# A change to a kernel

A Trainium2 kernel in raw Bass. Each change is traced through the code before it is run; then its result is given, and at the end why.

## The inputs

From the reference program:

~~~python
kernel_name = 'mk_flamingo_gated_d2_seqx_r8_30edf2'
~~~

The reference program's inputs, by name, type and shape:

~~~text
x: float32 [8, 256, 256]
ctx_1024: float32 [8, 64, 128]
g_xattn: float32 [2]
g_ffn: float32 [2]
L0_xattn_Wq: float32 [256, 2048]
L0_xattn_Wk: float32 [128, 2048]
L0_xattn_Wv: float32 [128, 2048]
L0_xattn_Wo: float32 [2048, 256]
L0_xattn_gq: float32 [128]
L0_xattn_gk: float32 [128]
L0_ffn_router_weight: float32 [64, 256]
L0_ffn_e_bias: float32 [64]
L0_ffn_w_gate: float32 [64, 256, 88]
L0_ffn_w_up: float32 [64, 256, 88]
L0_ffn_w_down: float32 [64, 88, 256]
L0_ffn_sh_gate: float32 [256, 88]
L0_ffn_sh_up: float32 [256, 88]
L0_ffn_sh_down: float32 [88, 256]
L1_xattn_Wq: float32 [256, 256]
L1_xattn_bq: float32 [256]
L1_xattn_Wk: float32 [128, 256]
L1_xattn_bk: float32 [256]
L1_xattn_Wv: float32 [128, 256]
L1_xattn_bv: float32 [256]
L1_xattn_Wkv_dca: float32 [128, 512]
L1_xattn_bkv_dca: float32 [512]
L1_xattn_qn_w: float32 [16]
L1_xattn_qn_b: float32 [16]
L1_xattn_kn_w: float32 [16]
L1_xattn_kn_b: float32 [16]
L1_xattn_kn_dca_w: float32 [16]
L1_xattn_kn_dca_b: float32 [16]
L1_xattn_Wo: float32 [256, 256]
L1_xattn_bo: float32 [256]
L1_ffn_gate_weight: float32 [8, 256]
L1_ffn_gate_up_weights: float32 [8, 352, 256]
L1_ffn_down_weights: float32 [8, 256, 176]
L1_ffn_shared_gate_up: float32 [704, 256]
L1_ffn_shared_down: float32 [256, 352]
~~~

## The kernel

This version passes the check below. Parts that the changes do not touch are left out, as marked.

~~~python
from contextlib import ExitStack
import concourse.bass as bass
from concourse import mybir
F32 = mybir.dt.float32
F32R = mybir.dt.float32r
I32 = mybir.dt.int32
ACT = mybir.ActivationFunctionType
ALU = mybir.AluOpType
AX = mybir.AxisListType
P = 128
B, SQ, DIM = 8, 256, 256
SKV, CDIM = 64, 128
T = B * SQ
NT = T // P
G = 4
NG = NT // G
C = DIM // P
# ... lines 18 to 28 left out
EPS0 = 1e-5
# ... lines 30 to 35 left out
class RingEnd:
    def __init__(self, ring):
        self.ring, self.base, self.even, self.k = ring, 0, 0, 0
    def at(self, before, each=0, i=0):
        assert each % 2 == 0
        self.base, self.even, self.k = before + each * i, before % 2, 0
# ... lines 42 to 54 left out
    def evacuated(self, eng, back=1):
        eng.wait_ge(self.ring.free, self.base + self.k - back + 1)
    def skip(self, n):
        self.k += n
class Chain:
    def __init__(self, eng, sem):
        self.eng, self.sem, self.base, self.k = eng, sem, 0, 0
    def at(self, base):
        self.base, self.k = base, 0
# ... lines 64 to 67 left out
    def wait(self, k=None):
        self.eng.wait_ge(self.sem, self.base + (self.k if k is None else k))
def flamingo(nc, a, out, stages=4):
    with ExitStack() as ctx:
# ... lines 72 to 105 left out
        before = sb("before", [P, 8, 8])
# ... lines 107 to 290 left out
        Q_PREP, Q_STEP = 4, 20
        S_PREP, S_STEP = 8, 16
        T_PREP, T_STEP = 8, 16
        T_HEADS = 8
        Q2, S2, T2 = Q_STEP * NG, S_PREP + S_STEP * NG, T_STEP * NG
        QR, SR, TR, TRF = 2, 2, 4, 3
        Q3, S3, T3 = Q2 + QR * NG, S2 + SR * NG, T2 + TR * NG + 3
# ... lines 298 to 306 left out
        def _(sp):
# ... lines 308 to 334 left out
            for e in done1.values():
# ... lines 336 to 362 left out
            def next_context(i):
                sp.wait_ge(t_ring.full, T4 + 1 if i is first_group else T4 + TF + TA * (i - 1) + 1)
                sp.dma_start(ctx_rows[:], ctx_d[(i + 1) * P:(i + 2) * P, :] if i is first_group else
                             ctx_d[bass.ds((i + 1) * P, P), :]).then_inc(ctx_loaded, 16)
            first_group = 0
# ... lines 368 to 384 left out
        def _(pool):
# ... lines 386 to 415 left out
            def scatter(i, q):
                pool.wait_ge(y_ready, 4 * i + q + 1)
                for e in range(2):
                    if not (i is first_step and q == 0):
# ... lines 420 to 451 left out
            first_group = 0
            def key_blocks(i):
                pool.wait_ge(t_ring.free, T4 + TA * i + (2 if i is first_group else 4))
# ... lines 455 to 464 left out
        def _(dve):
            qr = q_ring.end()
# ... lines 467 to 492 left out
            def row_stats(i):
                dve.sem_inc(wait_done, 1)
                for j in range(G):
                    ch.add(dve.bn_stats(stats[:, j, :], x[:, G * i + j, :]))
                ch.wait()
                dve.sem_inc(wait_done, 1)
                for j in range(G):
                    ch.add(dve.bn_aggr(mv[:, j, :], stats[:, j, :]))
                ch.wait()
# ... lines 502 to 505 left out
            def row_apply(i):
                for j in range(G):
                    dve.tensor_scalar(xn[:, j, :], x[:, G * i + j, :], mv[:, j, 0:1], rstd[:, j:j + 1],
                                      ALU.subtract, ALU.mult).then_inc(xn_ready, 1)
            def normed(i, eps):
                row_stats(i)
                row_roots(eps)
                row_apply(i)
            NORMED_CHAIN = 2 * G + 1 + ROOT_CHAIN
            def keys_in():
                for g in range(4):
                    dve.tensor_copy(ksb[:, 4 * g:4 * g + 4, :], qr.read(dve)[:].rearrange(
                        "p (h d) -> p h d", h=4)).then_inc(q_ring.free, 1)
            def key_squares(par):
                ksq = raw[:, par, 0:2, :].rearrange("p j (h d) -> p (j h) d", d=D0)
                qr.evacuated(dve)
# ... lines 522 to 526 left out
            def key_scale():
                ch.add(dve.tensor_scalar(kstat[:, 0, :], kstat[:, 0, :], 1.0 / D0, EPS0, ALU.mult, ALU.add))
# ... lines 529 to 533 left out
            def residual(m, j, i=None, gate=0, one_bank=False):
                dve.wait_ge(o_full, G * m + j + 1)
                i = m if i is None else i
# ... lines 537 to 543 left out
            def softmax_pieces(i, par):
# ... lines 545 to 553 left out
                def shift(j):
                    dve.tensor_tensor(tile(j), tile(j), over(small[:, j, 0, 0:H0]), ALU.subtract).then_inc(shifted, 1)
                def sums(j):
                    dve.wait_ge(exp_done, G * i + j + 1)
                    dve.sem_inc(wait_done, 1)
                    ch.add(dve.tensor_reduce(small[:, j, 1, 0:H0], tile(j), AX.X, ALU.add))
                    ch.wait()
                    ch.add(dve.reciprocal(small[:, j, 1, 0:H0], small[:, j, 1, 0:H0]))
                    ch.wait()
                def divide(j, before):
                    if before is not None:
                        dve.wait_ge(t_ring.full, before)
                    dve.tensor_tensor(prob.rearrange("p (h k) -> p h k", h=H0), tile(j),
                                      over(small[:, j, 1, 0:H0]), ALU.mult).then_inc(attn_ready, 1)
                return by_norm, maximum, shift, sums, divide
            dve.wait_ge(x_loaded, 16)
            normed(0, EPS0)
            keys_in()
            dve.wait_ge(gqk_loaded, 32)
            dve.scalar_tensor_tensor(out=gscale[:], in0=gqk[:, 0:1], scalar=float(D0) ** -0.5,
                                     in1=gqk[:, 1:2], op0=ALU.mult, op1=ALU.mult).then_inc(gqk_ready, 1)
            key_squares(1)
            key_scale()
            assert ch.k == PREP_CHAIN
            def split_tokens(i):
                dve.wait_ge(xnT_rounded, i + 1)
                dve.tensor_tensor(xnT_rest[:], xnT[:], xnT_top[:], ALU.subtract).then_inc(xnT_ready, 1)
            split_tokens(0)
            for g in range(4):
                dve.wait_ge(wq_rounded, g + 1)
                w = slice(512 * g, 512 * (g + 1))
                dve.tensor_tensor(wq_lo[:, :, w], wq[:, :, w], wq_hi[:, :, w], ALU.subtract).then_inc(wq_split, 1)
            def step(i, first_, last):
                qr.at(Q_PREP, Q_STEP, i)
                ch.at(PREP_CHAIN + STEP_CHAIN * i - (0 if first_ else SOFT_CHAIN))
                by_norm, maximum, shift, sums, divide = softmax_pieces(i - 1, (i + 1) % 2)
                t0 = T_PREP + T_STEP * i - T_HEADS + (0 if last else 2)
                def out(j):
                    residual(i - 1, j, one_bank=True)
                pieces = {0: (by_norm, 0, maximum, 0), 1: (shift, 0, by_norm, 1), 2: (maximum, 1, shift, 1),
                          3: (sums, 0), 4: (divide, 0), 5: (sums, 1), 6: (divide, 1, by_norm, 2),
                          7: (maximum, 2, shift, 2, out, 0), 8: (by_norm, 3, maximum, 3), 9: (sums, 2),
                          10: (divide, 2, out, 1), 11: (shift, 3), 13: (sums, 3), 14: (divide, 3, out, 2)}
                if not first_:
                    dve.wait_ge(s_ring.free, S_PREP + S_STEP * (i - 1) + 8)
                for h in range(H0):
                    dve.tensor_copy(qT[:, h % 3, :], qr.read(dve)[:]).then_inc(q_ring.free, 1)
                    if not first_:
                        run = pieces.get(h, ())
                        for piece, j in zip(run[0::2], run[1::2]):
                            if piece is divide:
# ... lines 605 to 622 stand in the diff
                if not last:
                    key_scale()
# ... lines 625 to 630 stand in the diff
            step(0, True, False)
# ... lines 632 to 638 stand in the diff
                for half in range(2):
                    dve.wait_ge(s_ring.free, S2 + SR * i + half + 1)
                    h = slice(half * 2 * P, (half + 1) * 2 * P)
                    at = sh_h[:, i, h]
                    dve.tensor_tensor(at, sh_g[:, h], qr.read(dve)[0:I0, 0:2 * P],
                                      ALU.mult).then_inc(q_ring.free, 1)
            dve.wait_ge(s_ring.free, S_PREP + S_STEP * (NG - 1) + 8)
            by_norm, maximum, shift, sums, divide = softmax_pieces(NG - 1, (NG - 1) % 2)
            T_LAST = T2 - T_HEADS + TRF
            for j in range(G):
                by_norm(j)
                maximum(j)
                shift(j)
                if j:
                    sums(j - 1)
# ... lines 654 to 661 stand in the diff
            def tiles(v, n=E0):
                return v.rearrange("p (j e) -> p j e", j=G)
            def group_max(dst, v):
                return dve.tensor_reduce(dst, v.rearrange("p (g e) -> p g e", e=8), AX.X, ALU.max)
            def wide(v, n=8):
                return v.unsqueeze(2).to_broadcast([P, v.shape[1], n])
            def by8(v):
                return v.rearrange("p (g e) -> p g e", e=8)
            def rank_below(dst, v, count, t0, t1):
                a0 = v.unsqueeze(2).to_broadcast([P, G, 8, 8])
                a1 = v.unsqueeze(3).to_broadcast([P, G, 8, 8])
                r0, r1 = (t.rearrange("p (j g k) -> p j g k", j=G, g=8) for t in (t0, t1))
                ch.add(dve.tensor_tensor(r0, a0, a1, ALU.is_gt))
                ch.add(dve.tensor_tensor(r1, a0, a1, ALU.is_ge))
                ch.wait()
                ch.add(dve.tensor_tensor(r1, r1, before[:].unsqueeze(1).to_broadcast([P, G, 8, 8]), ALU.mult))
                ch.wait()
                ch.add(dve.tensor_tensor(t0, t0, t1, ALU.max))
                ch.wait()
                ch.add(dve.tensor_reduce(t1[:, 0:8 * G], by8(t0), AX.X, ALU.add))
                ch.wait()
                ch.add(dve.tensor_scalar(dst, t1[:, 0:8 * G], count - 0.5, None, ALU.is_lt))
                ch.wait()
            dve.wait_ge(r_const, 3)
            dve.wait_ge(r_loaded, 64)
            dve.wait_ge(zeroed, 16 * (NA + 1))
            ROUTE_CHAIN = NORMED_CHAIN + 22 + 2 * G
            ROUTE_BASE = PREP_CHAIN + STEP_CHAIN * NG - KEY_CHAIN
            def route(i, last):
                ch.at(ROUTE_BASE + ROUTE_CHAIN * i)
                dve.wait_ge(t_ring.free, T2 - T_HEADS + TRF if i is first_group else T2 + TRF + TR * i - 1)
                if not last:
                    normed(i + 1, EPS0)
                if i is not first_group:
                    shared_product(i)
                if i is first_group:
                    residual(NG - 1, G - 2, one_bank=True)
                sig, sc, eq, oth, msk, rep, t0, t1, sel = [sigs[:, i % 2, :]] + part[1:8] + part[0:1]
                m = part[10]
                m1, cnt, m2, dup, gs, gm = (m[:, 32 * n:32 * n + 32] for n in range(6))
                top, sums = part[11][:, 0:32], part[11][:, 32:32 + G]
                ch.add(dve.tensor_tensor(tiles(sc), tiles(sig), e_bias[:].unsqueeze(1).to_broadcast([P, G, E0]),
                                         ALU.add))
                ch.wait()
                ch.add(group_max(m1, sc))
                ch.wait()
                ch.add(dve.tensor_tensor(by8(eq), by8(sc), wide(m1), ALU.is_equal))
                ch.wait()
                ch.add(dve.tensor_reduce(cnt, by8(eq), AX.X, ALU.add))
                ch.add(dve.scalar_tensor_tensor(out=oth, in0=eq, scalar=-FAR, in1=sc, op0=ALU.mult, op1=ALU.add))
                ch.wait()
                ch.add(group_max(m2, oth))
                ch.add(dve.tensor_scalar(dup, cnt, 1.5, 1.0, ALU.is_ge, ALU.subtract))
                ch.wait()
                ch.add(dve.scalar_tensor_tensor(out=dup, in0=dup, scalar=FAR, in1=m1, op0=ALU.mult, op1=ALU.add))
                ch.wait()
                ch.add(dve.tensor_tensor(m2, m2, dup, ALU.max))
                ch.wait()
                ch.add(dve.tensor_tensor(gs, m1, m2, ALU.add))
                ch.wait()
                rank_below(gm, gs.rearrange("p (j g) -> p j g", j=G), 4, t0, t1)
                ch.add(dve.tensor_tensor(by8(msk), by8(sc), wide(gm), ALU.mult))
                ch.wait()
                dve.sem_inc(wait_done, 1)
                for j in range(G):
                    ch.add(dve.max(top[:, 8 * j:8 * j + 8], tiles(msk)[:, j, :]))
                ch.wait()
                dve.sem_inc(wait_done, 1)
                for j in range(G):
                    ch.add(dve.match_replace(tiles(rep)[:, j, :], top[:, 8 * j:8 * j + 8], tiles(msk)[:, j, :],
                                             -FAR))
                ch.wait()
                ch.add(dve.tensor_tensor(sel, rep, msk, ALU.not_equal))
                ch.wait()
                ch.add(dve.tensor_tensor(t0, sel, sig, ALU.mult))
                ch.wait()
                ch.add(dve.tensor_reduce(sums, tiles(t0), AX.X, ALU.add))
                if i is not first_group:
# ... lines 740 to 745 stand in the diff
                ch.add(dve.tensor_scalar(sums, sums, 1e-20, None, ALU.add))
                ch.wait()
                ch.add(dve.reciprocal(sums, sums))
                ch.wait()
                dve.scalar_tensor_tensor(out=xw[:, i % 2, :, DIM:ROW], in0=tiles(t0), scalar=2.5,
                                         in1=sums.unsqueeze(2).to_broadcast([P, G, E0]), op0=ALU.mult,
                                         op1=ALU.mult).then_inc(rows_ready, 1)
                if i is first_group:
                    residual(NG - 1, G - 1, one_bank=True)
                    dve.wait_ge(o_read, 2 + NT)
                assert last or ch.k == ROUTE_CHAIN
            ch.at(ROUTE_BASE)
            ch.add(dve.memset(keys2, 0.0))
            ch.wait()
            ROUTE_BASE += 1
            first_group = 0
            route(first_group, False)
            for i in range(1, NG - 1):
                route(i, False)
            route(NG - 1, True)
            sl = Chain(dve, slot_chain)
            dve.wait_ge(t_ring.free, T2 + TR * NG)
            def largest(dst, src):
                for r in range(CAP // 8):
                    sl.add(dve.max(dst[:, 8 * r:8 * r + 8], src))
                    sl.wait()
                    if r < CAP // 8 - 1:
                        sl.add(dve.match_replace(src, dst[:, 8 * r:8 * r + 8], src, 0.0))
                        sl.wait()
            largest(cand[:], keyT[:])
            dve.drain().then_inc(slots_ready, 1)
            lr = t_ring.end()
            lr.at(T2 + TR * NG)
            dve.tensor_copy(lists[:], lr.read(dve)[:, 0:2 * E0]).then_inc(t_ring.free, 1)
            lr.evacuated(dve)
            dve.tensor_scalar(taken[:], lists[:, 0:E0], 0.0, None, ALU.is_gt).then_inc(list_step, 1)
            dve.tensor_scalar(keep[:], lr.read(dve)[:, 0:E0], spare[:, 0:1], float(CAP), ALU.add,
                              ALU.is_lt).then_inc(t_ring.free, 1)
            lr.evacuated(dve)
            dve.tensor_tensor(late[:], lists[:, E0:2 * E0], keep[:], ALU.mult).then_inc(list_step, 1)
            dve.tensor_copy(slotsT[:], lr.read(dve)[:, 0:E0]).then_inc(t_ring.free, 1)
            dve.wait_ge(t_ring.free, T3)
            sl.add(dve.tensor_scalar(part[0][:, 0:E0], slotsT[:], -1.0, float(K0 * T), ALU.mult, ALU.add))
            sl.add(dve.tensor_scalar(part[1][:, 0:E0], slotsT[:], 0.0, None, ALU.is_equal))
            sl.wait()
            sl.add(dve.tensor_copy(src_idx[:], part[0][:, 0:E0]))
            sl.add(dve.tensor_tensor(part[1][:, 0:E0], part[1][:, 0:E0], spare[:], ALU.mult))
            sl.wait()
            sl.add(dve.tensor_scalar(src_idx[:], src_idx[:], 3, None, ALU.logical_shift_right))
            sl.wait()
            sl.add(dve.tensor_tensor(dst_idx[:], src_idx[:], part[1][:, 0:E0], ALU.add))
# ... lines 797 to 801 left out
            def experts(i, last):
                qr.at(Q3, 4, i)
                for q in range(4):
# ... lines 805 to 807 left out
                    b = qr.read(dve)
                    dve.tensor_tensor(act_h[:, q % 2, :], act_g[:, q % 2, :], b[0:I0, 0:2 * P],
                                      ALU.mult).then_inc(q_ring.free, 1)
                    if i is not first_step:
# ... lines 812 to 836 left out
            def project_keys(par):
                b = qr.read(dve)[:].rearrange("p (s h d) -> p s h d", s=2, h=H1)
                bias = bkv1[:].rearrange("p (s h d) -> p s h d", s=2, h=H1)
                def values(o, bt, v_):
                    rows = slice(o * SKV, (o + 1) * SKV)
                    return dve.tensor_tensor(
                        v_blocks[rows, par, bt, :, o, :], v_[rows].rearrange("p (q o) d -> p q o d", o=2)[:, :, o, :],
                        bias[rows, 1].rearrange("p (q o) d -> p q o d", o=2)[:, :, o, :], ALU.add)
                for o in range(2):
                    values(o, o, b[:, 1])
                dve.tensor_tensor(qk1[:, G * H1:QK, :], b[:, 0], bias[:, 0], ALU.add).then_inc(q_ring.free, 1)
                b = qr.read(dve)[:, 0:DIM].rearrange("p (h d) -> p h d", h=H1)
                values(0, 1, b)
                values(1, 0, b).then_inc(q_ring.free, 1)
            def project_queries():
                for half in range(2):
                    dve.tensor_tensor(
                        qk1[:, 2 * half * H1:2 * (half + 1) * H1, :].rearrange("p (j h) d -> p j (h d)", j=2),
                        qr.read(dve)[:].rearrange("p (j n) -> p j n", j=2),
# ... lines 856 to 911 left out
            def attention(i, norm, last):
                ch.at(ATT_BASE + FRONT_CHAIN + NORMED_CHAIN + ATT_CHAIN * i)
                qr.at(Q4 + QA, QA, i)
# ... lines 915 to 940 left out
                if not last:
                    row_stats(norm)
                    row_roots(EPS0)
# ... lines 944 to 946 left out
                if not last:
                    row_apply(norm)
# ... lines 949 to 958 left out
            qr.at(Q4)
# ... lines 960 to 984 left out
            normed(0, EPS0)
            add_up(1)
            dve.wait_ge(acc_used, 2 * NA)
            row_stats(1)
            add_up(2)
            project_queries()
            row_roots(EPS0)
            deviation(2, 0, G * H1)
            scale_queries()
            row_apply(1)
# ... lines 995 to 1034 left out
            def products(i, j, before=None):
                for p in range(5):
                    if before is not None and p in (2, 4):
                        split_products(i, before, (0, 1) if p == 2 else (2, 3))
                    dve.wait_ge(s_ring.free, S5 + SM * i + 5 * j + p + 1)
                    b = qr.read(dve)
# ... lines 1041 to 1048 left out
            def mixture(i, last):
                ch.at(MIX_BASE + MIX_CHAIN * i)
                qr.at(Q5, QM, i)
                tr.at(T5 + TMF, TM, i)
                products(i, 0)
                if i is first_mixture:
                    split_down()
                if not last:
                    row_stats(i + 1)
                products(i, 1, 0)
                if not last:
                    row_roots(EPS0)
                residual(3 * NG + i, 0, i, 3)
                if not last:
                    row_apply(i + 1)
# ... lines 1064 to 1087 left out
        def _(act):
            sr, tr, qr = s_ring.end(), t_ring.end(), q_ring.end()
# ... lines 1090 to 1106 left out
            def values_in(p0, p1):
                for p in range(p0, p1):
                    b = sr.read(act)
                    lo = vw[0:SKV, :, p, :]
                    act.activation(lo, b[0:SKV, :].rearrange("p (b n) -> p b n", b=2), ACT.Copy)
                    act.activation(vw[SKV:P, 0, p, :], b[SKV:P, DIM:2 * DIM], ACT.Copy)
                    act.activation(vw[SKV:P, 1, p, :], b[SKV:P, 0:DIM], ACT.Copy).then_inc(s_ring.free, 1)
            def exponential(i, j, par):
                act.wait_ge(shifted, G * i + j + 1)
                v = raw[:, par, j, :]
                act.activation(v, v, ACT.Exp).then_inc(exp_done, 1)
            def attn_out(j):
                for g in range(2):
                    act.activation(attnT[:, j % 2, 4 * g:4 * g + 4, :], tr.read(act)[:].rearrange(
                        "p (h t) -> p h t", h=4), ACT.Copy).then_inc(t_ring.free, 1)
            def tokens_in():
                for c in range(C):
                    b = tr.read(act)
                    act.activation(xnT_top[:, c, :], b[:], ACT.Copy)
                    act.activation(xnT[:, c, :], b[:], ACT.Copy).then_inc(t_ring.free, 1)
                act.drain().then_inc(xnT_rounded, 1)
            def fold_in(half):
                for p in range(4 * half, 4 * half + 4):
                    act.activation(wvo[:, 2 * p:2 * p + 2, :], sr.read(act)[:].rearrange("p (o n) -> p o n", o=2),
                                   ACT.Copy).then_inc(s_ring.free, 1)
            context_in(0)
            tokens_in()
            act.wait_ge(gates_loaded, 32)
            act.activation(gates[:], gates[:], ACT.Tanh).then_inc(gates_ready, 1)
            fold_in(0)
            act.wait_ge(wq_loaded, 16)
            for g in range(4):
                w = slice(512 * g, 512 * (g + 1))
                act.activation(wq_hi[:, :, w], wq[:, :, w], ACT.Copy).then_inc(wq_rounded, 1)
            act.wait_ge(gqk_ready, 1)
            keys_in()
            fold_in(1)
            def step(i, first_, last):
                qr.at(Q_PREP, Q_STEP, i)
                sr.at(S_PREP - (0 if first_ else 4), S_STEP, i)
                tr.at(T_PREP - (0 if first_ else T_HEADS), T_STEP, i)
                def scores_out(pair):
                    b = sr.read(act)
                    act.activation(raw[:, i % 2, :, 2 * pair * SKV:2 * (pair + 1) * SKV],
                                   b[:].rearrange("p (j n) -> p j n", j=G), ACT.Copy).then_inc(s_ring.free, 1)
                exps, outs = {2: 0, 3: 1, 8: 2, 12: 3}, {5: 0, 8: 1, 12: 2, 15: 3}
                for h in range(H0):
                    qr.skip(1)
                    qr.evacuated(act)
                    act.activation(q2_hi[:, h % 3, :], qT[:, h % 3, :], ACT.Square)
                    if not (first_ and h < 2):
                        act.wait_ge(q2_split, H0 * i + h - 1)
                    act.activation(q2[h % 2], qT[:, h % 3, :], ACT.Square).then_inc(q2_ready, 1)
                    if not first_ and h < 2:
                        values_in(4 + 2 * h, 6 + 2 * h)
                    if not last and h == 4:
                        context_in((i + 1) % 2)
                    if not first_ and h in outs:
                        attn_out(outs[h])
                    if not first_ and h in exps:
                        exponential(i - 1, exps[h], (i + 1) % 2)
                    if h >= 3 and h % 2:
                        scores_out((h - 3) // 2)
# ... lines 1170 to 1206 stand in the diff
                    route_front(i + 1)
                rows = slice(half * E0, (half + 1) * E0)
                act.activation(keyT[rows, bass.ds(G * P * (i - half * (NG // 2)), G * P)], tr.read(act)[rows, :],
                               ACT.Copy).then_inc(t_ring.free, 1)
            for i in range(NG):
                route(i, i // (NG // 2), i == NG - 1)
            def transposed(q):
                act.activation(xgT[:, q % 2], tr.read(act)[:].rearrange(
                    "p (e c t) -> p e c t", e=2, c=C), ACT.Copy).then_inc(t_ring.free, 1)
            def experts(i, last):
                tr.at(T3 + 1, 4, i)
                sr.at(S3, 4, i)
                for q in range(4):
                    act.activation(act_g[:, q % 2, :], sr.read(act)[0:I0, 0:2 * P],
                                   ACT.Silu).then_inc(s_ring.free, 1)
                    if not (last and q == 3):
                        transposed(q + 1)
            tr.at(T3)
            transposed(0)
            with act.Fori(0, NQ - 1) as i:
                experts(i, False)
            experts(NQ - 1, True)
            def front(i, alone=False):
                b = tr.read(act)
                for kind, (lo, hi) in enumerate(((0, MAIN), (MAIN, SKV))):
                    dst = ctx1T[:, kind, :].rearrange("p (b k) -> p b k", b=3)
                    src = b[:, 0:P].rearrange("p (b k) -> p b k", b=2)
                    act.activation(dst[:, 0:2, lo:hi], src[:, :, lo:hi], ACT.Copy)
                    ins = act.activation(dst[:, 2, lo:hi], src[:, 0, lo:hi], ACT.Copy)
                ins.then_inc(t_ring.free, 1)
                if not alone:
                    tokens1_in()
            def tokens1_in():
                for c in range(C):
                    act.activation(xnT[:, c, :], tr.read(act)[:], ACT.Copy).then_inc(t_ring.free, 1)
            def squares(i, lo=0, hi=QK):
                act.wait_ge(q_ring.free, Q4 + QA * i + (QA if lo == 0 else 2))
                act.activation(qk1_sq[:, lo:hi, :], qk1[:, lo:hi, :], ACT.Square).then_inc(q1_squared, 1)
            def keys1_in():
                src = tr.read(act)[:, 0:C * P].rearrange("p (n k) -> p n k", k=SKV)
                dst = k1T[:].rearrange("p c (b k) -> p (c b) k", b=2)
                for n, (lo, hi) in enumerate(((0, MAIN), (MAIN, SKV))):
                    ins = act.activation(dst[:, :, lo:hi], src[:, :, lo:hi], ACT.Identity,
                                         scale=norm_cols[:, 2 + 2 * n:3 + 2 * n], bias=norm_cols[:, 3 + 2 * n:4 + 2 * n])
                ins.then_inc(t_ring.free, 1)
            def queries1_in():
                for c in range(C):
                    act.activation(q1T[:, c, :], tr.read(act)[:], ACT.Identity, scale=norm_cols[:, 0:1],
                                   bias=norm_cols[:, 1:2]).then_inc(t_ring.free, 1)
            def scores_in(i):
                for j in range(G):
                    for c in range(C):
                        act.activation(soft[:, j, c * 512:(c + 1) * 512], sr.read(act)[:], ACT.Copy,
# ... lines 1260 to 1272 left out
            def attention(i, last):
                sr.at(S4 + SA, SA, i)
                tr.at(T4 + TF, TA, i)
                def exponential(j):
                    act.wait_ge(shifted, NT + 2 * (G * i + j) + 2)
                    act.activation(soft[:, j, :], soft[:, j, :], ACT.Exp).then_inc(exp_done, 1)
                def attn_out(j):
                    for g in range(2):
                        act.activation(attnT[:, j % 2, 4 * g:4 * g + 4, :], tr.read(act)[:].rearrange(
                            "p (h t) -> p h t", h=4), ACT.Copy).then_inc(t_ring.free, 1)
# ... lines 1283 to 1288 left out
                exponential(0)
                exponential(1)
# ... lines 1291 to 1295 left out
                attn_out(0)
                exponential(2)
                if last:
                    round_weights(0)
                exponential(3)
                if last:
                    round_weights(1)
                attn_out(1)
# ... lines 1304 to 1308 left out
                attn_out(2)
                context_out(1)
                attn_out(3)
# ... lines 1312 to 1324 left out
            sr.at(S4)
# ... lines 1326 to 1336 left out
            def mixture(i, last):
                sr.at(S5, SM, i)
                tr.at(T5 + TMF, TM, i)
                def silu(j, before=None):
                    for p in range(5):
                        if before is not None and p in (2, 4):
                            act_out(before, (0, 1) if p == 2 else (2, 3))
                        b = sr.read(act)
# ... lines 1345 to 1360 left out
                if i is first_mixture:
# ... lines 1362 to 1377 left out
        def _(pe):
            qr, sr, tr = q_ring.end(), s_ring.end(), t_ring.end()
# ... lines 1380 to 1383 left out
            def keys():
                for g in range(4):
                    pe.matmul(qr.fill(pe)[:], ctxK[:], wk[:, 512 * g:512 * (g + 1)],
# ... lines 1387 to 1394 left out
            def fold(half):
# ... lines 1396 to 1398 left out
                for p in range(4 * half, 4 * half + 4):
                    b = sr.fill(pe)
# ... lines 1401 to 1404 left out
            def values(par, p0, p1):
                for p in range(p0, p1):
                    b = sr.fill(pe)
                    for o in range(2):
                        mm = pe.matmul(b[:, o * DIM:(o + 1) * DIM], ctxV[:, par, o * SKV:o * SKV + P],
                                       wvo[:, 2 * p + o, :], start=True, stop=True)
                    mm.then_inc(s_ring.full, 1)
            def transpose_xn(m, settled=True):
                pe.wait_ge(xn_ready, G * (m + 1))
                for c in range(C):
                    b = tr.fill(pe)
                    for j in range(G):
                        mm = pe.transpose(b[:, j * P:(j + 1) * P], xn[:, j, c * P:(c + 1) * P], ident[:])
                    mm.then_inc(t_ring.full, 1)
                if settled:
                    tr.evacuated(pe)
            pe.wait_ge(const_ready, 2)
            context_in(0)
            tr.evacuated(pe)
# ... lines 1424 to 1437 left out
            def output(i, j, later=0):
                tr.evacuated(pe, 1 + later)
                pe.wait_ge(o_read, G * i + j + 2)
                for p in range(8):
                    mm = pe.matmul(o_banks[0][:, 0:DIM], attnT[:, j % 2, p, :], vw[:, j // 2, p, :],
                                   start=(p == 0), stop=(p == 7))
                mm.then_inc(o_full, 1)
            def step(i, first_, last):
                qr.at(Q_PREP, Q_STEP, i)
                sr.at(S_PREP - (0 if first_ else 4), S_STEP, i)
                tr.at(T_PREP - (0 if first_ else T_HEADS), T_STEP, i)
                pe.wait_ge(xnT_ready, i + 1)
                s_bank = [None]
                def scores(h, done):
                    qr.evacuated(pe, done - h)
                    pe.wait_ge(q2_split, H0 * i + h + 1)
                    place = [(h ^ 1) if j >= 2 else h for j in range(G)]
                    for half in range(2):
                        at, row = slice(half * 2 * P, (half + 1) * 2 * P), place[2 * half]
                        for n, v in enumerate((q2_hi, q2_lo)):
                            mm = pe.matmul(n_bank[0:H0, at], band_r[:, H0 - 1 - row:2 * H0 - 1 - row],
                                           v[:, h % 3, at], start=(h == half == n == 0),
                                           stop=(h == H0 - 1 and half == n == 1))
                    if h == H0 - 1:
                        mm.then_inc(q_norm, 1)
                    if h % 2 == 0:
                        s_bank[0] = sr.fill(pe)
                    for j in range(G):
                        at = (2 * j + place[j] % 2) * SKV
                        mm = pe.matmul(s_bank[0][:, at:at + SKV], qT[:, h % 3, j * P:(j + 1) * P],
                                       kT[:, h, (j // 2) * SKV:(j // 2 + 1) * SKV], start=True, stop=True)
                    if h % 2:
                        mm.then_inc(s_ring.full, 1)
                turns, outs = {5: 0, 8: 1, 12: 2, 15: 3}, {6: 0, 9: 1, 13: 2}
                for h in range(H0):
                    b = qr.fill(pe)
                    if first_ and h % 4 == 0:
                        pe.wait_ge(wq_split, h // 4 + 1)
                    terms = [(w, v, c) for c in range(C) for w, v in (
                        (wq_hi, xnT_top), (wq_hi, xnT_rest), (wq_lo, xnT_top))]
                    for n, (w, v, c) in enumerate(terms):
                        mm = pe.matmul(b[:], w[:, c, h * D0:(h + 1) * D0], v[:, c, :],
                                       start=(n == 0), stop=(n == len(terms) - 1))
                    mm.then_inc(q_ring.full, 1)
                    if not first_ and h < 2:
                        values((i - 1) % 2, 4 + 2 * h, 6 + 2 * h)
                    if not last and h == 4:
                        context_in(i + 1)
                    if not first_ and h in turns:
                        transpose_attn(i - 1, turns[h])
                    if not first_ and h in outs:
                        output(i - 1, outs[h])
                    if h >= 2:
                        scores(h - 2, h + 1)
                scores(H0 - 2, H0)
                scores(H0 - 1, H0)
# ... lines 1494 to 1524 stand in the diff
                        for c in range(C):
                            mm = pe.matmul(b[0:I0, 0:2 * P], sh_gu[:, c, o:o + I0],
# ... lines 1527 to 1539 stand in the diff
                    route_front(i + 1)
                pe.wait_ge(key_ready, i + 1)
                b = tr.fill(pe)
                pe.sem_inc(pe_wait_done, 1)
                for j in range(G):
                    mm = pe.transpose(b[:, j * P:(j + 1) * P], keys2[:, j].rearrange("p h e -> p (h e)"), ident[:])
                mm.then_inc(t_ring.full, 1)
            first_group = 0
            route(first_group, False)
            with pe.Fori(1, NG - 1) as i:
                route(i, False)
            route(NG - 1, True)
            tr.at(T2 + TR * NG)
            pe.wait_ge(slots_ready, 1)
            pe.transpose(tr.fill(pe)[:, 0:P], cand[:], ident[:]).then_inc(t_ring.full, 1)
            pe.wait_ge(list_step, 1)
            pe.matmul(tr.fill(pe)[:, 0:E0], ones[:], taken[:], start=True, stop=True).then_inc(t_ring.full, 1)
            pe.wait_ge(list_step, 2)
            pe.wait_ge(reversal_ready, 2)
            b = tr.fill(pe)[:, 0:E0]
            pe.matmul(b, ident[:], lists[:, 0:E0], start=True, stop=False)
            pe.matmul(b, reversal[:], late[:], start=False, stop=True).then_inc(t_ring.full, 1)
            def transpose_rows(i, q):
                pe.wait_ge(xg_loaded[q], 32 * (i + 1))
                b = tr.fill(pe)
                for e in range(2):
                    for c in range(C):
                        at = (2 * e + c) * P
                        mm = pe.transpose(b[:, at:at + P], xg[:, q, e, c * P:(c + 1) * P], ident[:])
                mm.then_inc(t_ring.full, 1)
            def experts(i, last):
                qr.at(Q3, 4, i)
                sr.at(S3, 4, i)
                tr.at(T3 + 1, 4, i)
                for q in range(4):
                    pe.wait_ge(w_loaded[q], 32 * (i + 1))
                    tr.evacuated(pe)
                    for ring, end, o in ((s_ring, sr, 0), (q_ring, qr, I0)):
                        b = end.fill(pe)
                        for e in range(2):
                            for c in range(C):
                                mm = pe.matmul(b[0:I0, e * P:(e + 1) * P], w_gu[:, q, e, c, o:o + I0],
                                               xgT[:, q % 2, e, c, :], start=(c == 0), stop=(c == C - 1))
                        mm.then_inc(ring.full, 1)
                    if not (last and q == 3):
                        transpose_rows(i + (q + 1) // 4, (q + 1) % 4)
                    qr.evacuated(pe)
                    if q < 2:
                        pe.wait_ge(y_ready if i is not first_step else o_read,
                                   4 * i + q - 1 if i is not first_step else 2 + NT)
                    else:
# ... lines 1591 to 1602 left out
            first_group = 0
            def front(i):
                pe.wait_ge(ctx_loaded, 16 * (NG + i + 1))
                pe.transpose(tr.fill(pe)[:, 0:P], ctx_rows[:], ident[:]).then_inc(t_ring.full, 1)
                if i is not first_group:
                    transpose_xn(2 * NG + i)
                else:
                    tr.evacuated(pe)
                    projections(i)
            def projections(i):
                if i is not first_group:
                    tr.evacuated(pe, 5)
                for swapped in range(2):
                    b = qr.fill(pe)[:, 0:DIM] if swapped else qr.fill(pe)[:]
# ... lines 1617 to 1621 left out
            def project_queries():
                for half in range(2):
                    b = qr.fill(pe)
# ... lines 1625 to 1647 left out
            def scores1(i):
                pe.wait_ge(t_ring.free, T4 + TF + TA * i)
                pe.wait_ge(k_blocks_ready, 4 * (i + 1))
                for j in range(G):
                    for c in range(C):
                        pe.matmul(sr.fill(pe)[:], q1T[:, c, j * P:(j + 1) * P],
# ... lines 1654 to 1665 left out
            def attention(i, last):
                qr.at(Q4 + QA, QA, i)
                sr.at(S4 + SA, SA, i)
# ... lines 1669 to 1684 left out
                def contexts(j):
                    tr.evacuated(pe, tr.k - place["a", j] + 1)
# ... lines 1687 to 1693 left out
                def output(j):
                    pe.wait_ge(c1_ready, G * i + j + 1)
                    b = o_banks[j % 2][:, DIM:2 * DIM]
                    for c in range(C):
                        pe.matmul(b, c1T[:, j % 2, c, :], wo1[:, c, :], start=(c == 0), stop=False)
                    pe.matmul(b, ones[0:1, 0:P], bo1[:], start=False, stop=True).then_inc(o_full, 1)
# ... lines 1700 to 1707 left out
                output(0)
                transpose_attn(3)
                output(1)
# ... lines 1711 to 1715 left out
                output(2)
                output(3)
# ... lines 1718 to 1720 left out
            qr.at(Q4)
            sr.at(S4)
# ... lines 1723 to 1742 left out
            def mixture(i, last):
                qr.at(Q5, QM, i)
                sr.at(S5, SM, i)
                tr.at(T5 + TMF, TM, i)
                def gates_ups(j, before=None):
                    for p in range(5):
                        if before is not None and p in (2, 4):
                            turn(before, (0, 1) if p == 2 else (2, 3))
                        for o, (ring, end) in enumerate(((s_ring, sr), (q_ring, qr))):
# ... lines 1752 to 1769 left out
                def down(j):
                    pe.wait_ge(o_read, G * (3 * NG + i) + j + 1)
                    for f in range(FC):
                        n = min(P, W1 - f * P)
                        if f % 4 == 0:
                            tr.evacuated(pe, tr.k - turned[j] + 4 - f // 4)
# ... lines 1776 to 1782 left out
                if i is first_mixture:
# ... lines 1784 to 1788 left out
                if not last:
                    tr.evacuated(pe)
# ... lines 1791 to 1835 left out
~~~

## The check

Each version is built for the chip and then run in the instruction-level simulator with its race detector on. The run must end, and the outputs must be finite and agree with the reference within bounds. A version can fail by a data race, a semaphore race, a deadlock, NaN or inf, wrong values, a read of memory that it has not written, or a refusal by the build. The simulator fills memory that was never written with NaN and refuses most reads of bytes that still belong to an earlier tile. The race detector takes semaphore waits and drains, with what follows from them, as order. Queue order serves between TensorE's matmuls and transposes, except in the row-tile case below; on another engine it does not order a compute instruction's write after an earlier compute instruction's read, whatever the distance. It also counts as data races, when nothing orders them, two engines on one PSUM bank and 32-partition quadrant, reads included; two matmuls from different row tiles of one tiling mode into one bank and quadrant; and two Pool instructions in which different Q7 cores both read or both write the same 16 partitions, the cores being counted from each operand's start partition. A wait on an engine's compute instruction covers its earlier compute instructions. Most reads of SBUF or PSUM bytes last written under another tensor's name are refused, padding included.

## Change 1, to the kernel above

~~~diff
--- before.py
+++ after.py
@@ -605,18 +605,17 @@
                                 divide(j, t0 + 2 * j if j else None)
                             else:
                                 piece(j)
-                    if h == 12 and not last:
-                        row_stats(i + 1)
-                    if h == 15 and not last:
+                    if h == 12:
+                        row_stats(0 if last else i + 1)
+                    if h == 15:
                         row_roots(EPS0)
-                if not last:
-                    row_apply(i + 1)
+                row_apply(0 if last else i + 1)
                 dve.wait_ge(q_norm, 2 * i + 1)
                 dve.tensor_copy(n_rows[:], n_bank[0:H0, :]).then_inc(n_copied, 1)
                 if not last:
                     keys_in()
                     key_squares((i + 1) % 2)
-                if not first_:
+                if not (first_ or last):
                     out(3)
                 dve.wait_ge(q_norm, 2 * i + 2)
                 ch.add(dve.tensor_scalar(qvar[:], n_bank[:, 0:G * H0], 1.0 / D0, EPS0, ALU.mult, ALU.add))
@@ -625,6 +624,8 @@
                     split_tokens(i + 1)
                 ch.wait()
                 inverse_root(rq[:], qvar[:], G * H0)
+                if last:
+                    out(3)
                 assert first_ or last or ch.k == STEP_CHAIN, (ch.k, STEP_CHAIN)
             dve.wait_ge(gates_ready, 1)
             dve.wait_ge(x_rest_loaded, 16)
@@ -632,7 +633,6 @@
             with dve.Fori(1, NG - 1) as i:
                 step(i, False, False)
             step(NG - 1, False, True)
-            normed(0, EPS0)
             first_group = 0
             def shared_product(i):
                 qr.at(Q2, QR, i)
@@ -654,8 +654,6 @@
                     divide(j - 1, T_LAST + 2 * (j - 1) if j > 1 else None)
                 if j > 1:
                     residual(NG - 1, j - 2, one_bank=True)
-                if j == 2:
-                    shared_product(0)
             sums(G - 1)
             divide(G - 1, T_LAST + 2 * (G - 1))
             dve.drain().then_inc(done1["dve"], 1)
@@ -740,6 +738,8 @@
                     dve.wait_ge(t_ring.free, T2 + TRF + TR * i)
                 dve.tensor_tensor(keys2[:, :, i // (NG // 2), :], tiles(sel), key_base[:, G * i:G * (i + 1)].unsqueeze(
                     2).to_broadcast([P, G, E0]), ALU.mult).then_inc(key_ready, 1)
+                if i is first_group:
+                    shared_product(i)
                 ch.wait()
                 if i > 1:
                     dve.wait_ge(table_stored[i % 2], 16 * (i // 2))
@@ -1170,37 +1170,47 @@
                 scores_out(H0 // 2 - 1)
                 if not last:
                     tokens_in()
-                values_in(0, 8 if last else 4)
-                if not last:
+                if not last:
+                    values_in(0, 4)
                     keys_in()
             step(0, True, False)
             with act.Fori(1, NG - 1) as i:
                 step(i, False, False)
             step(NG - 1, False, True)
-            def route_front(i):
-                sr.at(S2, SR, i)
+            def rows_in(i):
                 for c in range(C):
                     act.activation(xnT[:, c, :], tr.read(act)[:], ACT.Copy).then_inc(t_ring.free, 1)
                 if i > 1:
                     act.wait_ge(table_stored[i % 2], 16 * (i // 2))
                 act.activation(xw[:, i % 2, :, 0:DIM], xn[:], ACT.Copy)
+            def sigmoids(i):
                 act.activation(sigs[:, i % 2, :], tr.read(act)[:, 0:G * E0], ACT.Sigmoid).then_inc(t_ring.free, 1)
+            def silus(i):
+                sr.at(S2, SR, i)
                 if i is not first_group:
                     act.wait_ge(q_ring.free, Q2 + QR * i)
                 for half in range(2):
                     act.activation(sh_g[:, half * 2 * P:(half + 1) * 2 * P], sr.read(act)[0:I0, 0:2 * P],
                                    ACT.Silu).then_inc(s_ring.free, 1)
+            def route_front(i):
+                rows_in(i)
+                sigmoids(i)
+                silus(i)
             first_group = 0
-            exponential(NG - 1, 0, (NG - 1) % 2)
             tr.at(T2 - T_HEADS)
-            route_front(first_group)
-            for j in range(G):
-                if j + 1 < G:
-                    exponential(NG - 1, j + 1, (NG - 1) % 2)
+            rows_in(first_group)
+            for j in range(3):
+                exponential(NG - 1, j, (NG - 1) % 2)
+                values_in(3 * j, min(3 * j + 3, 8))
+            sigmoids(first_group)
+            attn_out(0)
+            exponential(NG - 1, G - 1, (NG - 1) % 2)
+            for j in range(1, G):
                 attn_out(j)
             act.drain().then_inc(done1["act"], 1)
             for e in done1.values():
                 act.wait_ge(e, 1)
+            silus(first_group)
             def route(i, half, last):
                 tr.at(T2 + TRF, TR, i)
                 if not last:
@@ -1494,31 +1504,31 @@
                 if not last:
                     keys()
                     transpose_xn(i + 1, False)
-                if not first_:
-                    output(i - 1, G - 1, 0 if last else C)
+                if not (first_ or last):
+                    output(i - 1, G - 1, C)
                 pe.wait_ge(n_copied, i + 1)
                 pe.sem_inc(pe_wait_done, 1)
                 for j in range(G):
                     mm = pe.transpose(n_bank[:, j * H0:(j + 1) * H0], n_rows[:, j * P:(j + 1) * P],
                                       ident[0:H0, 0:H0])
                 mm.then_inc(q_norm, 1)
-                values(i % 2, 0, 8 if last else 4)
-                if not last:
+                if not last:
+                    values(i % 2, 0, 4)
                     transpose_keys(i + 1)
             step(0, True, False)
             for i in range(1, NG - 1):
                 step(i, False, False)
             step(NG - 1, False, True)
-            def route_front(i):
-                qr.at(Q2, QR, i)
-                sr.at(S2, SR, i)
-                transpose_xn(NG + i)
+            def logits_out():
                 b = tr.fill(pe)
                 for j in range(G):
                     for c in range(C):
                         mm = pe.matmul(b[:, j * E0:(j + 1) * E0], xnT[:, c, j * P:(j + 1) * P], rwT[:, c, :],
                                        start=(c == 0), stop=(c == C - 1))
                 mm.then_inc(t_ring.full, 1)
+            def shared_gates(i):
+                qr.at(Q2, QR, i)
+                sr.at(S2, SR, i)
                 for half in range(2):
                     for ring, end, o in ((s_ring, sr, 0), (q_ring, qr, I0)):
                         b = end.fill(pe)
@@ -1527,13 +1537,22 @@
                                            xnT[:, c, half * 2 * P:(half + 1) * 2 * P], start=(c == 0),
                                            stop=(c == C - 1))
                         mm.then_inc(ring.full, 1)
+            def route_front(i):
+                transpose_xn(NG + i)
+                logits_out()
+                shared_gates(i)
             pe.wait_ge(r_loaded, 64)
             tr.at(T2 - T_HEADS)
-            route_front(0)
+            transpose_xn(NG, False)
+            output(NG - 2, G - 1, C)
+            tr.evacuated(pe)
+            logits_out()
+            values((NG - 1) % 2, 0, 8)
             for j in range(G):
                 transpose_attn(NG - 1, j)
                 output(NG - 1, j)
             pe.drain().then_inc(done1["pe"], 1)
+            shared_gates(0)
             def route(i, last):
                 tr.at(T2 + TRF, TR, i)
                 if not last:
~~~

### Trace

**1. The hunks in order.**
- DVE `step`: `row_stats`, `row_roots` and `row_apply` now also run in the last step, on group 0. `out(3)` of the last step moves behind `inverse_root`. Touches `x`, `stats`, `mv`, `rstd`, `xn`, `xn_ready`, the chain.
- DVE: `normed(0, EPS0)` after the last step is removed.
- DVE tail: `shared_product(0)` leaves `j == 2` and goes into `route(0)` after `key_ready`. Touches `q_ring`, `sh_g`, `sh_h`.
- ACT: `values_in(0, 8)` leaves the last step. `route_front` splits into `rows_in`, `sigmoids`, `silus`. The tail is reordered, and `silus(first_group)` follows the `done1` waits.
- PE: the last step loses `output(NG - 2, 3)` and `values(.., 0, 8)`. `route_front` splits, the tail is reordered, and `shared_gates(0)` follows the drain.

**2. Chain counts.** Does the chain still reach `ROUTE_BASE = PREP_CHAIN + STEP_CHAIN * NG - KEY_CHAIN`? The last step starts at `PREP_CHAIN + 3*STEP_CHAIN - SOFT_CHAIN`. It now adds to the chain everything a middle step adds except the keys, so it ends at `PREP_CHAIN + 4*STEP_CHAIN - SOFT_CHAIN - KEY_CHAIN`. The tail's softmax pieces add `SOFT_CHAIN`. That equals the constant, since `NORMED_CHAIN` moved inside the step and `normed(0)` went out.

**3. Is group 0 of `x` final at h = 12 of step 3?** `residual(0, j)` runs in step 1 as `out(0)` to `out(3)`. Steps 2 and 3 update groups 1 and 2. DVE has waited on its own later chain counts between (step 2's `ch.wait()`), so the write is ordered before `bn_stats`.

**4. `xn` overwritten by `row_apply(0)`.** Its last reader is PE `transpose_xn(3, False)` in step 2. DVE in step 3 has waited in `qr.read(dve)` for fills that PE issued later, and a wait covers earlier PE instructions. `xn_ready` becomes 4·5 = 20, which `transpose_xn(NG, False)` awaits as `G * (NG + 1)`. Next overwrite: `normed(1)` in `route(0)` waits `t_ring.free >= T2 - T_HEADS + TRF` = 64 − 8 + 3 = 59. The increment to 59 is the sigmoid's, issued on ACT after `xw ... xn[:]`, so that read is covered.

**5. `t_ring` by numbers.** The last step begins at 48 and makes 8 fills, to 56. `tr.at(T2 - T_HEADS)` is 56 on both sides. PE fills xnT 56 and 57, logits 58, then attention 59 to 66, ending at 67 = `T2 + TRF`. ACT reads two in `rows_in`, one in `sigmoids`, then two per `attn_out`: the same order.

`output(NG - 2, G - 1, C)` waits for 56 + 2 − 3 + 1 = 56 frees, so the last `attn_out(3)` of the step is complete. `tr.evacuated(pe)` then waits for 58, so `logits_out` reads a written `xnT`.

**6. `s_ring`.** The last step begins at `S_PREP - 4 + 48` and makes 4 + 8 fills, reaching `S_PREP + 56`; eight values follow, giving `S_PREP + 64 = S2`. No `sr.at` comes between on either engine: `logits_out` does not touch `sr`, and ACT's `silus` sets it only later. ACT's calls are (0,3), (3,6), (6,8): eight reads. The DVE wait `S_PREP + S_STEP * (NG - 1) + 8` equals `S_PREP + 56`, all scores. Parity `(NG - 1) % 2` is 1, as `i % 2` was.

**7. `vw` overwritten under `output(NG - 2, 3)`?** PE issues that output before `values(...)`. ACT's `values_in` waits for the full count of a values matmul, which covers the output. For the new contents, `output(NG - 1, 0)` waits in `tr.evacuated` for `attn_out(0)`, issued on ACT after all `values_in`. `attnT[:, 1]`, read by that old output, is next written by `attn_out(1)`, behind later PE transposes. Ordered.

**8. Cycle through DVE `out(3)`?** It waits `o_full` 12, from PE after `transpose_xn(NG)`. That needs `xn_ready` 20, from `row_apply(0)`, which DVE issues before its `q_norm` waits. PE's `o_read` wait is 4·2 + 3 + 2 = 13, met by `out(2)` at h = 14. No cycle.

**9. Tail trips.**
- j = 0: DVE reaches `shift(0)`; ACT runs exp 0 and values 0 to 2.
- j = 1: `shift(1)`, `sums(0)`, `divide(0, None)`. Overwriting `prob` is safe because `q_norm` 2i+2 follows PE's last `transpose_attn`.
- j = 2: `shift(2)` needs nothing from PE, so ACT passes exp 2, values 6 and 7, the sigmoid and reaches `attn_out(0)`. PE fills 59 and 60. `divide(1)` waits for `t_ring.full` 59 + 2 = 61, which comes. `residual(3, 0)` needs `output(3, 0)`, which needs `attn_out(0)`; that stands before exp 3 on ACT.
- j = 3: `shift(3)` releases exp 3, then `attn_out(1)`; `divide(2)` waits for 63, `residual(3, 1)` follows.

Had `attn_out(0)` stood after exp 3, `shift(3)` would have waited for it in a ring; it does not.

**10. Barrier and `shared_gates(0)`.** PE's `output(3, 3)` waits `o_read` 17, so `residual(3, 2)`, at the start of `route(0)`; DVE does not need `silus(0)` to get there. PE then drains, ACT passes `done1`, PE issues `shared_gates(0)` and ACT `silus(0)`. DVE's `shared_product(0)` waits `s_ring.free` S2 + 1 and S2 + 2, then `q_ring.full`.

Before that point DVE needs only `sigs` 0, covered by the wait for 59. `key_ready` for group 0 has no wait on ring counts beyond it. PE may stop in `shared_gates(1)` for a `q_ring` slot and ACT in `silus(1)` for `Q2 + QR`, and `shared_product(0)` releases both. No cycle.

**11. `xnT` overwritten by `rows_in(1)` while `shared_gates(0)` reads it?** ACT's `silus(0)` does not cover the last q matmul. `rows_in(1)` however waits for the full count of `transpose_xn(NG + 1)`, issued on PE after it. That closes it. `sh_g` is guarded by `act.wait_ge(q_ring.free, Q2 + QR * i)`.

**12. Earlier write of `xw`.** `rows_in(0)` now runs before exp 0 and before PE reads `wvo` and `ctxV` in `values`. If `xw` shared bytes with those or with DVE's `rq` scratch, this would race. The allocations (lines 72 to 290) are left out. In the earlier version `xw` was already written before `done1`, with `vw` and `raw` live, which suggests its own space without proving it.

`out(3)` after `inverse_root` keeps the same o bank handshake. The body of `residual` is partly unseen.

**13. Operands.** No new instruction form appears; the PSUM reads stay on ACT and DVE. `first_group` is bound before `silus` and `shared_product` are called.

**14. Weighing.** No fault is found on the printed lines. The riskiest new access is `rows_in(0)` ahead of the last softmax. Its `xnT` and `xn` parts are closed by `pe.wait_ge(xn_ready, G * (m + 1))` with ACT's wait on `t_ring.full`; the placement of `xw` stays unseen. The forecast is that the version passes.

Verdict before the run: it passes the check (chance of passing: 77 in 100).

### Result

The version passed the check. It also gave the right result on a Trainium2 chip.

## Why change 1 passed

A near version deadlocked:

~~~text
DeadlockException: Deadlock detected!
simulate(): machine quiescent with 37 timeline(s) still parked — deadlock:
  Core 0: PE waits for DVE, DVE waits for ACT, ACT waits for PE.
  The program has branches, so an instruction said to be still to come may never run.
  Core 0: PE is stuck at I-7189 (Matmult, kernel.py:1449): o_read (Sem138) is 16 and must be >= 17. DVE I-1609 (TensorScalarPtr, kernel.py:538) would add 1, but comes 4 instructions after I-1603, where DVE is stuck; 33 more instructions would add to it.
  Core 0: DVE is stuck at I-1603 (EventSemaphore, just before kernel.py:643): s
~~~

From that version to this one:

~~~diff
--- before.py
+++ after.py
@@ -691,5 +691,6 @@
                 if not last:
                     normed(i + 1, EPS0)
-                shared_product(i)
+                if i is not first_group:
+                    shared_product(i)
                 if i is first_group:
                     residual(NG - 1, G - 2, one_bank=True)
@@ -738,4 +739,6 @@
                 dve.tensor_tensor(keys2[:, :, i // (NG // 2), :], tiles(sel), key_base[:, G * i:G * (i + 1)].unsqueeze(
                     2).to_broadcast([P, G, E0]), ALU.mult).then_inc(key_ready, 1)
+                if i is first_group:
+                    shared_product(i)
                 ch.wait()
                 if i > 1:
~~~

The weakest place is DVE's `shared_product(0)`. Its `dve.wait_ge(s_ring.free, S2 + SR * i + half + 1)` needs ACT's `silus(first_group)`. ACT runs that only after every `done1` wait, PE's `pe.drain().then_inc(done1["pe"], 1)` among them. That drain follows `output(NG - 1, 3)`, which waits `pe.wait_ge(o_read, G * i + j + 2)`, that is 4·3 + 3 + 2 = 17. The 17th count comes from DVE's `residual(NG - 1, G - 2, one_bank=True)`.

So that residual must precede `shared_product(0)` on DVE's queue. `if i is not first_group:` keeps the early call away, and the call after `key_ready` runs it later.

The near version called `shared_product(i)` first for group 0 too. Its message shows the cycle: PE at a Matmult with `o_read` 16 and 17 needed; the increment in DVE I-1609, four instructions after the I-1603 where DVE is stuck; DVE waiting for ACT and ACT for PE. The message breaks off at DVE's semaphore, likely `s_ring.free`.

The deciding rule comes from the code and the message: an engine's queue cannot pass a wait whose release depends on a later instruction of that queue.

The trace in hindsight. The forecast was right. Step 10 decided it: `residual(3, 2)` stands ahead of `shared_product(0)`, and 17 recounts.

One phrase in step 10 is false: "Before that point DVE needs only `sigs` 0". `residual(NG - 1, G - 2, ...)` also waits for `o_full` 4·3 + 2 + 1 = 15, and DVE passes `r_const`, `r_loaded` and `zeroed` waits. The 15 comes from `output(3, 2)`, whose `o_read` 16 the earlier `residual(3, 1)` supplies.

Step 12 rests on left-out allocations and part of `residual`; the passing check met no fault there, and the chip run's result was right. Step 14 ranks `rows_in(0)` riskiest, but the near version broke at `shared_product(0)`.

To carry over. When a consumer's wait is moved in a change that also puts its producer behind a wait for several engines' drains, list what each of those engines needs to reach its drain, and check that the consumer's queue issues those increments before the moved wait.
